# First full kernel: four conditional residual layers, hand-synchronised over five engines as a pipeline over batches

A Trainium2 kernel in raw Bass, reviewed for correctness before it was run.

## The reference

~~~python
import numpy as np
import jax
import jax.numpy as jnp
def _softmax(x, axis=-1):
    return jax.nn.softmax(x, axis=axis)
def _gelu(x):
    return jax.nn.gelu(x, approximate=True)
def _silu(x):
    return jax.nn.silu(x)
def _sigmoid(x):
    return jax.nn.sigmoid(x)
def _layernorm(x, axis=-1, eps=1e-05):
    m = jnp.mean(x, axis=axis, keepdims=True)
    v = jnp.var(x, axis=axis, keepdims=True)
    return (x - m) / jnp.sqrt(v + eps)
def _scatter_add(tgt, idx, src, axis=0):
    return tgt.at[idx].add(src)
def _segment_sum(src, seg, n):
    return jax.ops.segment_sum(src, seg, n)
kernel_name = 'mk_cond_resid_d4_seqx_r2_4bebe5'
def setup_inputs(seed: int=0):
    np.random.seed(seed)
    _w = jnp.asarray
    def _rec_inputs():
        import jax
        import jax.numpy as jnp
        _rk = jax.random.key(seed)
        x = -0.000125 + 0.9999 * jax.random.normal(jax.random.fold_in(_rk, 1), (32, 128, 2048), jnp.float32)
        _lenS = 128 - jax.random.randint(jax.random.fold_in(_rk, 7), (32,), 0, max(1, 128 // 4) + 1, jnp.int32)
        _lenS2 = 128 - jax.random.randint(jax.random.fold_in(_rk, 8), (32,), 0, max(1, 128 // 4) + 1, jnp.int32)
        cond_128 = 0.0061147 + 1.02565 * jax.random.normal(jax.random.fold_in(_rk, 11), (32, 128), jnp.float32)
        fside_S_0 = -0.022604 + 0.987366 * jax.random.normal(jax.random.fold_in(_rk, 12), (128,), jnp.float32)
        return (x, cond_128, fside_S_0)
    x, cond_128, fside_S_0 = _rec_inputs()
    def _L0_cond_setup():
        import jax, jax.numpy as jnp
        import numpy as np
        K = 8
        T = 1.0
        D_EMBD = 128
        IN_C = 128
        OUT_C = 128
        BS = 32
        H = 2048
        HID = 128
        key = jax.random.key(seed)
        ks = jax.random.split(key, 10)
        s = lambda fan_in: 1.0 / np.sqrt(fan_in)
        return {'x': jax.random.normal(ks[0], (BS, IN_C, H), dtype=jnp.float32), 'embedding': jax.random.normal(ks[1], (BS, D_EMBD), dtype=jnp.float32), 'W0': jax.random.normal(ks[2], (D_EMBD, HID), dtype=jnp.float32) * s(D_EMBD), 'b0': jnp.zeros((HID,), dtype=jnp.float32), 'W1': jax.random.normal(ks[3], (HID, HID), dtype=jnp.float32) * s(HID), 'b1': jnp.zeros((HID,), dtype=jnp.float32), 'W2': jax.random.normal(ks[4], (HID, K), dtype=jnp.float32) * s(HID), 'b2': jnp.zeros((K,), dtype=jnp.float32), 'weight': jax.random.normal(ks[5], (K, OUT_C, IN_C, 1), dtype=jnp.float32) * s(IN_C), 'bias_k': jax.random.normal(ks[6], (K, OUT_C), dtype=jnp.float32) * 0.1}
    _L0_cond_all = _L0_cond_setup()
    _L0_cond_in = {k: v for k, v in _L0_cond_all.items() if k in ('W0', 'b0', 'W1', 'b1', 'W2', 'b2', 'weight', 'bias_k')}
    del _L0_cond_all
    def _L1_cond_setup():
        import jax, jax.numpy as jnp
        import numpy as np
        from jax import lax
        N, C_IN, L = (32, 128, 2048)
        C_OUT, K, GROUPS = (128, 9, 4)
        C_DIM, PAD, STRIDE = (128, 4, 1)
        key = jax.random.key(seed)
        k1, k2, k3, k4, k5 = jax.random.split(key, 5)
        x = jax.random.normal(k1, (N, C_IN, L), dtype=jnp.float32)
        c = jax.random.normal(k2, (N, C_DIM), dtype=jnp.float32)
        weight = jax.random.normal(k3, (C_OUT, C_IN // GROUPS, K), dtype=jnp.float32)
        c_weight = jax.random.normal(k4, (C_OUT, C_DIM), dtype=jnp.float32)
        bias = jax.random.normal(k5, (C_OUT,), dtype=jnp.float32)
        return {'x': x, 'c': c, 'weight': weight, 'c_weight': c_weight, 'bias': bias}
    _L1_cond_all = _L1_cond_setup()
    _L1_cond_in = {k: v for k, v in _L1_cond_all.items() if k in ('weight', 'c_weight')}
    del _L1_cond_all
    def _L2_cond_setup():
        import jax, jax.numpy as jnp
        import numpy as np
        K = 8
        T = 1.0
        D_EMBD = 128
        IN_C = 128
        OUT_C = 128
        BS = 32
        H = 2048
        HID = 128
        key = jax.random.key(seed)
        ks = jax.random.split(key, 10)
        s = lambda fan_in: 1.0 / np.sqrt(fan_in)
        return {'x': jax.random.normal(ks[0], (BS, IN_C, H), dtype=jnp.float32), 'embedding': jax.random.normal(ks[1], (BS, D_EMBD), dtype=jnp.float32), 'W0': jax.random.normal(ks[2], (D_EMBD, HID), dtype=jnp.float32) * s(D_EMBD), 'b0': jnp.zeros((HID,), dtype=jnp.float32), 'W1': jax.random.normal(ks[3], (HID, HID), dtype=jnp.float32) * s(HID), 'b1': jnp.zeros((HID,), dtype=jnp.float32), 'W2': jax.random.normal(ks[4], (HID, K), dtype=jnp.float32) * s(HID), 'b2': jnp.zeros((K,), dtype=jnp.float32), 'weight': jax.random.normal(ks[5], (K, OUT_C, IN_C, 1), dtype=jnp.float32) * s(IN_C), 'bias_k': jax.random.normal(ks[6], (K, OUT_C), dtype=jnp.float32) * 0.1}
    _L2_cond_all = _L2_cond_setup()
    _L2_cond_in = {k: v for k, v in _L2_cond_all.items() if k in ('W0', 'b0', 'W1', 'b1', 'W2', 'b2', 'weight', 'bias_k')}
    del _L2_cond_all
    def _L3_cond_setup():
        import jax, jax.numpy as jnp
        import numpy as np
        K = 8
        T = 1.0
        D_EMBD = 128
        IN_C = 128
        OUT_C = 128
        BS = 32
        H = 2048
        HID = 128
        key = jax.random.key(seed)
        ks = jax.random.split(key, 10)
        s = lambda fan_in: 1.0 / np.sqrt(fan_in)
        return {'x': jax.random.normal(ks[0], (BS, IN_C, H), dtype=jnp.float32), 'embedding': jax.random.normal(ks[1], (BS, D_EMBD), dtype=jnp.float32), 'W0': jax.random.normal(ks[2], (D_EMBD, HID), dtype=jnp.float32) * s(D_EMBD), 'b0': jnp.zeros((HID,), dtype=jnp.float32), 'W1': jax.random.normal(ks[3], (HID, HID), dtype=jnp.float32) * s(HID), 'b1': jnp.zeros((HID,), dtype=jnp.float32), 'W2': jax.random.normal(ks[4], (HID, K), dtype=jnp.float32) * s(HID), 'b2': jnp.zeros((K,), dtype=jnp.float32), 'weight': jax.random.normal(ks[5], (K, OUT_C, IN_C, 1), dtype=jnp.float32) * s(IN_C), 'bias_k': jax.random.normal(ks[6], (K, OUT_C), dtype=jnp.float32) * 0.1}
    _L3_cond_all = _L3_cond_setup()
    _L3_cond_in = {k: v for k, v in _L3_cond_all.items() if k in ('W0', 'b0', 'W1', 'b1', 'W2', 'b2', 'weight', 'bias_k')}
    del _L3_cond_all
    return {'x': x, 'cond_128': cond_128, 'fside_S_0': fside_S_0, 'L0_cond_W0': _L0_cond_in['W0'], 'L0_cond_b0': _L0_cond_in['b0'], 'L0_cond_W1': _L0_cond_in['W1'], 'L0_cond_b1': _L0_cond_in['b1'], 'L0_cond_W2': _L0_cond_in['W2'], 'L0_cond_b2': _L0_cond_in['b2'], 'L0_cond_weight': _L0_cond_in['weight'], 'L0_cond_bias_k': _L0_cond_in['bias_k'], 'L1_cond_weight': _L1_cond_in['weight'], 'L1_cond_c_weight': _L1_cond_in['c_weight'], 'L2_cond_W0': _L2_cond_in['W0'], 'L2_cond_b0': _L2_cond_in['b0'], 'L2_cond_W1': _L2_cond_in['W1'], 'L2_cond_b1': _L2_cond_in['b1'], 'L2_cond_W2': _L2_cond_in['W2'], 'L2_cond_b2': _L2_cond_in['b2'], 'L2_cond_weight': _L2_cond_in['weight'], 'L2_cond_bias_k': _L2_cond_in['bias_k'], 'L3_cond_W0': _L3_cond_in['W0'], 'L3_cond_b0': _L3_cond_in['b0'], 'L3_cond_W1': _L3_cond_in['W1'], 'L3_cond_b1': _L3_cond_in['b1'], 'L3_cond_W2': _L3_cond_in['W2'], 'L3_cond_b2': _L3_cond_in['b2'], 'L3_cond_weight': _L3_cond_in['weight'], 'L3_cond_bias_k': _L3_cond_in['bias_k']}
def reference(x, cond_128, fside_S_0, L0_cond_W0, L0_cond_b0, L0_cond_W1, L0_cond_b1, L0_cond_W2, L0_cond_b2, L0_cond_weight, L0_cond_bias_k, L1_cond_weight, L1_cond_c_weight, L2_cond_W0, L2_cond_b0, L2_cond_W1, L2_cond_b1, L2_cond_W2, L2_cond_b2, L2_cond_weight, L2_cond_bias_k, L3_cond_W0, L3_cond_b0, L3_cond_W1, L3_cond_b1, L3_cond_W2, L3_cond_b2, L3_cond_weight, L3_cond_bias_k):
    import jax
    import jax.numpy as jnp
    def _L0_cond_ref(x, embedding, W0, b0, W1, b1, W2, b2, weight, bias_k):
        import jax, jax.numpy as jnp
        import numpy as np
        K = 8
        T = 1.0
        D_EMBD = 128
        IN_C = 128
        OUT_C = 128
        BS = 32
        H = 2048
        HID = 128
        h = jax.nn.gelu(embedding @ W0 + b0, approximate=False)
        h = jax.nn.gelu(h @ W1 + b1, approximate=False)
        att = jax.nn.softmax((h @ W2 + b2) / T, axis=-1)
        agg_w = jnp.einsum('bk,koi->boi', att, weight[..., 0])
        agg_b = att @ bias_k
        out = jnp.einsum('boi,bih->boh', agg_w, x) + agg_b[:, :, None]
        return out
    def _L1_cond_ref(x, c, weight, c_weight, bias):
        import jax, jax.numpy as jnp
        import numpy as np
        from jax import lax
        N, C_IN, L = (32, 128, 2048)
        C_OUT, K, GROUPS = (128, 9, 4)
        C_DIM, PAD, STRIDE = (128, 4, 1)
        out = lax.conv_general_dilated(x, weight, window_strides=(STRIDE,), padding=[(PAD, PAD)], dimension_numbers=('NCH', 'OIH', 'NCH'), feature_group_count=GROUPS)
        ctx = jnp.einsum('nd,od->no', c, c_weight)
        out = out + ctx[:, :, None] + bias[None, :, None]
        return out
    def _L2_cond_ref(x, embedding, W0, b0, W1, b1, W2, b2, weight, bias_k):
        import jax, jax.numpy as jnp
        import numpy as np
        K = 8
        T = 1.0
        D_EMBD = 128
        IN_C = 128
        OUT_C = 128
        BS = 32
        H = 2048
        HID = 128
        h = jax.nn.gelu(embedding @ W0 + b0, approximate=False)
        h = jax.nn.gelu(h @ W1 + b1, approximate=False)
        att = jax.nn.softmax((h @ W2 + b2) / T, axis=-1)
        agg_w = jnp.einsum('bk,koi->boi', att, weight[..., 0])
        agg_b = att @ bias_k
        out = jnp.einsum('boi,bih->boh', agg_w, x) + agg_b[:, :, None]
        return out
    def _L3_cond_ref(x, embedding, W0, b0, W1, b1, W2, b2, weight, bias_k):
        import jax, jax.numpy as jnp
        import numpy as np
        K = 8
        T = 1.0
        D_EMBD = 128
        IN_C = 128
        OUT_C = 128
        BS = 32
        H = 2048
        HID = 128
        h = jax.nn.gelu(embedding @ W0 + b0, approximate=False)
        h = jax.nn.gelu(h @ W1 + b1, approximate=False)
        att = jax.nn.softmax((h @ W2 + b2) / T, axis=-1)
        agg_w = jnp.einsum('bk,koi->boi', att, weight[..., 0])
        agg_b = att @ bias_k
        out = jnp.einsum('boi,bih->boh', agg_w, x) + agg_b[:, :, None]
        return out
    x = x + _L0_cond_ref(x, cond_128, L0_cond_W0, L0_cond_b0, L0_cond_W1, L0_cond_b1, L0_cond_W2, L0_cond_b2, L0_cond_weight, L0_cond_bias_k)
    x = x + _L1_cond_ref(x, cond_128, L1_cond_weight, L1_cond_c_weight, fside_S_0)
    x = x + _L2_cond_ref(x, cond_128, L2_cond_W0, L2_cond_b0, L2_cond_W1, L2_cond_b1, L2_cond_W2, L2_cond_b2, L2_cond_weight, L2_cond_bias_k)
    x = x + _L3_cond_ref(x, cond_128, L3_cond_W0, L3_cond_b0, L3_cond_W1, L3_cond_b1, L3_cond_W2, L3_cond_b2, L3_cond_weight, L3_cond_bias_k)
    return x
_drawn_inputs = setup_inputs
def setup_inputs(seed=0):
    import zlib
    import numpy as np
    out = dict(_drawn_inputs(seed))
    spreads = {'L0_cond_b0': (0.0, 0.728),
     'L0_cond_b1': (0.0, 0.447),
     'L0_cond_b2': (0.0, 0.416),
     'L2_cond_b0': (0.0, 0.747),
     'L2_cond_b1': (0.0, 0.385),
     'L2_cond_b2': (0.0, 0.44),
     'L3_cond_b0': (0.0, 0.613),
     'L3_cond_b1': (0.0, 0.398),
     'L3_cond_b2': (0.0, 0.311)}
    factors = {'L2_cond_bias_k': 36.771, 'L3_cond_bias_k': 40.863}
    for name, (base, spread) in spreads.items():
        noise = np.random.default_rng([zlib.crc32(name.encode()), seed]).standard_normal(out[name].shape)
        drawn = base * np.exp(spread * noise) if base else spread * noise
        out[name] = jnp.asarray(drawn.astype(out[name].dtype))
    for name, factor in factors.items():
        out[name] = (out[name] * factor).astype(out[name].dtype)
    return out
~~~

## The kernel

A first version; none has passed the check yet.

The kernel computes the attention weights of the three mixture layers once, then runs the 32 batches through a software pipeline that spans several slots. Layer 0 writes a polyphase layout, so the 9-tap grouped convolution becomes three shifted dense matmuls. Layers 2 and 3 are fused into one 128x128 matrix and one bias column per batch. The convolution and the fused product split each operand into a high and a low float32r part, to keep close to fp32 accuracy. Every cross-engine hand-off is a counted semaphore, with the slot index turned into a wait value by `Slot.count` and `Slot.pairs`.

~~~python
from contextlib import ExitStack
import concourse.bass as bass
from concourse import mybir
F32 = mybir.dt.float32
F32R = mybir.dt.float32r
ALU = mybir.AluOpType
ACT = mybir.ActivationFunctionType
AX_X = mybir.AxisListType.X
P = 128
B = 32
L = 2048
K = 8
PH = 4
G = 4
CG = P // G
T = L // PH
TAPS = 9
SHIFTS = 3
NL = 3
DMA = 16
REMAPS = G * PH
FIRST, LAST = -2, B + 1
C_ATT0, C_ATT23, C_C0, C_D, C_C2, C_C3 = 0, K, 3 * K, 3 * K + G, 3 * K + 2 * G, 3 * K + 2 * G + 1
COLS = 3 * K + 2 * G + 2
ROWS = LAST - FIRST + 1
LOOP_FROM, LOOP_TO = 4, B - 3
ERF_P = [-2.72614225801306e-10, 2.77068142495902e-08, -2.10102402082508e-06, -5.69250639462346e-05,
         -7.34990630326855e-04, -2.95459980854025e-03, -1.60960333262415e-02]
ERF_Q = [-1.45660718464996e-05, -2.13374055278905e-04, -1.68282697438203e-03, -7.37332916720468e-03,
         -1.42647390514189e-02]
class Slot:
    def __init__(self, i, r):
        self.i, self.r = i, r
        self.known = isinstance(i, int)
    def count(self, per, ahead, extra):
        return self.i * (2 * per) + (per * (self.r + ahead) + extra)
    def pairs(self, per, ahead):
        return self.i * per + per * ((self.r + ahead) // 2)
    def parity(self, ahead):
        return (self.r + ahead) % 2
    def batch(self, ahead):
        return self.i * 2 + (self.r + ahead)
    def has(self, ahead):
        return not self.known or 0 <= 2 * self.i + self.r + ahead < B
def wait(eng, semaphore, value):
    if not isinstance(value, int) or value > 0:
        eng.wait_ge(semaphore, value)
def run_slots(eng, body):
    for b in range(FIRST, LOOP_FROM):
        body(Slot(b // 2, b % 2))
    with eng.Fori(LOOP_FROM // 2, (LOOP_TO + 1) // 2) as i:
        body(Slot(i, 0))
        body(Slot(i, 1))
    for b in range(LOOP_TO + 1, LAST + 1):
        body(Slot(b // 2, b % 2))
def cond_resid_kernel(nc, x, cond_t, w0, w1, w2, b0, b1, b2, mix, bias0, bias2, bias3, conv, c_weight,
                      fside, eye, out):
    with ExitStack() as ctx:
        def sb(name, shape, dt=F32):
            return ctx.enter_context(nc.sbuf_tensor(name, shape, dt))
        def sem(name):
            return ctx.enter_context(nc.semaphore(name))
        cond_sb = sb("cond_sb", [P, B])
        w0_sb = sb("w0_sb", [P, NL, P])
        w1_sb = sb("w1_sb", [P, NL, P])
        w2_sb = sb("w2_sb", [P, NL, K])
        b0_sb = sb("b0_sb", [P, NL])
        b1_sb = sb("b1_sb", [P, NL])
        b2_sb = sb("b2_sb", [1, NL * K])
        mix_sb = sb("mix_sb", [P, NL, K, P])
        bias0_sb = sb("bias0_sb", [K, G, P])
        bias2_sb = sb("bias2_sb", [K, P])
        bias3_sb = sb("bias3_sb", [K, P])
        cw_sb = sb("cw_sb", [P, G, P])
        fside_sb = sb("fside_sb", [1, G, P])
        eye_sb = sb("eye_sb", [P, P])
        ones_sb = sb("ones_sb", [B, P])
        conv_f = sb("conv_f", [P, G, SHIFTS, P])
        conv_hi = sb("conv_hi", [P, G, SHIFTS, P], F32R)
        conv_lo = sb("conv_lo", [P, G, SHIFTS, P], F32R)
        pre = sb("pre", [P, NL, B])
        arg = sb("arg", [P, NL, B])
        sq = sb("sq", [P, NL, B])
        num = sb("num", [P, NL, B])
        den = sb("den", [P, NL, B])
        hid0 = sb("hid0", [P, NL, B])
        hid1 = sb("hid1", [P, NL, B])
        lmax = sb("lmax", [B, NL])
        lsub = sb("lsub", [B, NL, K])
        lexp = sb("lexp", [B, NL, K])
        lsum = sb("lsum", [B, NL])
        linv = sb("linv", [B, NL])
        att = sb("att", [B, NL, K])
        att_diag = sb("att_diag", [B, NL, B, K])
        att_t = sb("att_t", [K, NL, B])
        table = sb("table", [P, ROWS, COLS])
        cur = [sb(f"cur{j}", [P, COLS]) for j in range(2)]
        a0 = [sb(f"a0_{j}", [P, P]) for j in range(2)]
        a2 = [sb(f"a2_{j}", [P, P]) for j in range(2)]
        a3 = [sb(f"a3_{j}", [P, P]) for j in range(2)]
        m_hi = [sb(f"m_hi{j}", [P, P], F32R) for j in range(2)]
        m_lo = [sb(f"m_lo{j}", [P, P], F32R) for j in range(2)]
        e_col = [sb(f"e_col{j}", [P, 1]) for j in range(2)]
        x_sb = [sb(f"x_sb{j}", [P, PH, T]) for j in range(2)]
        x1_hi = [sb(f"x1_hi{j}", [P, G, T + 2], F32R) for j in range(2)]
        x1_lo = [sb(f"x1_lo{j}", [P, G, T + 2], F32R) for j in range(2)]
        x2_poly = [sb(f"x2_poly{j}", [P, G, T]) for j in range(2)]
        x2_chan = [sb(f"x2_chan{j}", [P, PH, T]) for j in range(2)]
        x2_hi = [sb(f"x2_hi{j}", [P, PH, T], F32R) for j in range(2)]
        x2_lo = [sb(f"x2_lo{j}", [P, PH, T], F32R) for j in range(2)]
        y_sb = [sb(f"y_sb{j}", [P, PH, T]) for j in range(2)]
        def bank(name):
            return ctx.enter_context(nc.psum_tensor(name, [P, 512], F32))
        l0_ps = [bank(f"l0_ps{j}") for j in range(2)]
        cv_ps = [bank(f"cv_ps{j}") for j in range(2)]
        y_ps = [bank(f"y_ps{j}") for j in range(2)]
        m_ps = bank("m_ps")
        net_ps = bank("net_ps")
        net_loaded = sem("net_loaded")
        mix_loaded = sem("mix_loaded")
        bias_loaded = sem("bias_loaded")
        conv_loaded = sem("conv_loaded")
        x_loaded = [sem(f"x_loaded{j}") for j in range(2)]
        remapped = [sem(f"remapped{j}") for j in range(2)]
        stored = [sem(f"stored{j}") for j in range(2)]
        ones_set = sem("ones_set")
        setup_step = sem("setup_step")
        setup_pe = sem("setup_pe")
        exp_done = sem("exp_done")
        att_in_table = sem("att_in_table")
        bias_in_table = sem("bias_in_table")
        zero_cols = sem("zero_cols")
        conv_split = sem("conv_split")
        cur_set = sem("cur_set")
        mixed0 = sem("mixed0")
        mixed23 = sem("mixed23")
        l0_done = sem("l0_done")
        x1_hi_done = sem("x1_hi_done")
        x1_lo_done = sem("x1_lo_done")
        conv_done = sem("conv_done")
        x2_done = sem("x2_done")
        x2_hi_done = sem("x2_hi_done")
        x2_lo_done = sem("x2_lo_done")
        m_done = sem("m_done")
        m_hi_done = sem("m_hi_done")
        m_lo_done = sem("m_lo_done")
        y_done = sem("y_done")
        y_out = sem("y_out")
        block = ctx.enter_context(nc.Block())
        @block.sync
        def _(sp):
            for dst, src in ((cond_sb, cond_t), (w0_sb, w0), (b0_sb, b0), (w1_sb, w1), (b1_sb, b1), (w2_sb, w2),
                             (b2_sb, b2)):
                sp.dma_start(dst[:], src).then_inc(net_loaded, DMA)
            sp.dma_start(eye_sb[:], eye).then_inc(mix_loaded, DMA)
            sp.dma_start(mix_sb[:], mix).then_inc(mix_loaded, DMA)
            for dst, src in ((bias0_sb, bias0), (bias2_sb, bias2), (bias3_sb, bias3), (cw_sb, c_weight),
                             (fside_sb, fside)):
                sp.dma_start(dst[:], src).then_inc(bias_loaded, DMA)
            def slot(s):
                if s.has(2):
                    wait(sp, l0_done, s.count(G, 0, G))
                    sp.dma_start(x_sb[s.parity(2)][:], x[bass.ds(s.batch(2), 1)].rearrange(
                        "b c q t -> c (b q) t")).then_inc(x_loaded[s.parity(2)], DMA)
                if s.known and 2 * s.i + s.r == FIRST:
                    sp.dma_start(conv_f[:], conv).then_inc(conv_loaded, DMA)
                if s.has(-3):
                    wait(sp, y_out, s.count(PH, -3, PH))
                    sp.dma_start(out[bass.ds(s.batch(-3), 1)].rearrange("b c q t -> c (b q) t"),
                                 y_sb[s.parity(-3)][:]).then_inc(stored[s.parity(-3)], DMA)
                if s.has(0):
                    j = s.parity(0)
                    for g in range(G):
                        wait(sp, x2_done, s.count(G, 0, g + 1))
                        for p in range(PH):
                            sp.dma_start(x2_chan[j][CG * g:CG * (g + 1), p, :],
                                         x2_poly[j][CG * p:CG * (p + 1), g, :]).then_inc(remapped[j], DMA)
            run_slots(sp, slot)
            s = Slot((LAST + 1) // 2, (LAST + 1) % 2)
            sp.wait_ge(y_out, PH * B)
            sp.dma_start(out[B - 1], y_sb[s.parity(-3)][:]).then_inc(stored[s.parity(-3)], DMA)
            for j in range(2):
                sp.wait_ge(stored[j], DMA * (B // 2))
        @block.tensor
        def _(pe):
            pe.wait_ge(net_loaded, 7 * DMA)
            for n in range(NL):
                mm = pe.matmul(net_ps[:, B * n:B * (n + 1)], w0_sb[:, n, :], cond_sb[:], start=True, stop=True)
            mm.then_inc(setup_pe, 1)
            pe.wait_ge(setup_step, HID0)
            for n in range(NL):
                mm = pe.matmul(m_ps[:, B * n:B * (n + 1)], w1_sb[:, n, :], hid0[:, n, :], start=True, stop=True)
            mm.then_inc(setup_pe, 1)
            pe.wait_ge(ones_set, 1)
            pe.matmul(net_ps[0:B, 128:128 + NL * K], ones_sb[0:1, 0:B], b2_sb[:], start=True, stop=False,
                      skip_group_check=True)
            pe.wait_ge(setup_step, HID1)
            for n in range(NL):
                mm = pe.matmul(net_ps[0:B, 128 + K * n:128 + K * (n + 1)], hid1[:, n, :], w2_sb[:, n, :],
                               start=False, stop=True, skip_group_check=True)
            mm.then_inc(setup_pe, 1)
            pe.wait_ge(setup_step, DIAG)
            for n, ps in enumerate((l0_ps[0], l0_ps[1], cv_ps[0])):
                mm = pe.matmul(ps[:, 0:B * K], ones_sb[:], att_diag[:, n].rearrange("a b k -> a (b k)"),
                               start=True, stop=True)
            mm.then_inc(setup_pe, 1)
            pe.wait_ge(mix_loaded, 2 * DMA)
            for n in range(NL):
                mm = pe.transpose(m_ps[0:K, 128 + B * n:128 + B * (n + 1)], att[:, n, :], eye_sb[0:B, 0:B])
            mm.then_inc(setup_pe, 1)
            pe.wait_ge(bias_loaded, 5 * DMA)
            for g in range(G):
                pe.matmul(y_ps[1][:, B * g:B * (g + 1)], cw_sb[:, g, :], cond_sb[:], start=True, stop=False)
                mm = pe.matmul(y_ps[1][:, B * g:B * (g + 1)], fside_sb[:, g, :], ones_sb[0:1, 0:B],
                               start=False, stop=True)
            pe.wait_ge(setup_step, ATT_T)
            for g in range(G):
                pe.matmul(y_ps[0][:, B * g:B * (g + 1)], bias0_sb[:, g, :], att_t[:, 0, :], start=True, stop=True)
            pe.matmul(y_ps[0][:, B * G:B * (G + 1)], bias2_sb[:], att_t[:, 1, :], start=True, stop=True)
            mm = pe.matmul(y_ps[0][:, B * (G + 1):B * (G + 2)], bias3_sb[:], att_t[:, 2, :], start=True, stop=True)
            mm.then_inc(setup_pe, 1)
            def layer0(s, g):
                if g == 0:
                    pe.wait_ge(x_loaded[s.parity(1)], s.pairs(DMA, 3))
                    pe.wait_ge(mixed0, s.count(K, 1, K))
                wait(pe, x1_lo_done, s.count(G, 1, g - 1))
                for q in range(PH):
                    mm = pe.matmul(l0_ps[g % 2][CG * q:CG * (q + 1), 0:T], a0[s.parity(1)][:, CG * g:CG * (g + 1)],
                                   x_sb[s.parity(1)][:, q, :], start=True, stop=True)
                mm.then_inc(l0_done, 1)
            def convolve(s, g):
                j = s.parity(0)
                pe.wait_ge(x1_lo_done, s.count(G, 0, g + 1))
                if s.known and 2 * s.i + s.r == 0 and g == 0:
                    pe.wait_ge(conv_split, 2)
                    pe.wait_ge(zero_cols, 4)
                wait(pe, x2_done, s.count(G, 0, g - 1))
                n = 0
                for sh in range(SHIFTS):
                    for w, a in ((conv_hi, x1_hi), (conv_lo, x1_hi), (conv_hi, x1_lo)):
                        mm = pe.matmul(cv_ps[g % 2][:, 0:T], w[:, g, sh, :], a[j][:, g, sh:sh + T],
                                       start=(n == 0), stop=(n == 3 * SHIFTS - 1))
                        n += 1
                mm.then_inc(conv_done, 1)
            def product(s):
                j = s.parity(-2)
                pe.wait_ge(cur_set, s.count(1, 0, 3))
                pe.wait_ge(mixed23, s.count(2 * K, -2, 2 * K))
                wait(pe, m_lo_done, s.count(1, -2, 0))
                pe.matmul(m_ps[:, 0:P], a2[j][:], a3[j][:], start=True, stop=True)
                pe.matmul(m_ps[:, P:P + 1], a3[j][:], cur[s.parity(0)][:, C_C2:C_C2 + 1],
                          start=True, stop=True).then_inc(m_done, 1)
            def output(s, p):
                j = s.parity(-2)
                if p == 0:
                    pe.wait_ge(m_lo_done, s.count(1, -2, 1))
                pe.wait_ge(x2_lo_done, s.count(PH, -2, p + 1))
                wait(pe, y_out, s.count(PH, -2, p - 1))
                for n, (w, a) in enumerate(((m_hi, x2_hi), (m_lo, x2_hi), (m_hi, x2_lo))):
                    mm = pe.matmul(y_ps[p % 2][:, 0:T], w[j][:], a[j][:, p, :], start=(n == 0), stop=(n == 2))
                mm.then_inc(y_done, 1)
            def slot(s):
                if s.has(-2):
                    product(s)
                for g in range(G):
                    if s.has(1):
                        layer0(s, g)
                    if s.has(0):
                        convolve(s, g)
                    if s.has(-2):
                        output(s, g)
            run_slots(pe, slot)
        @block.scalar
        def _(act):
            act.wait_ge(setup_step, LSUB)
            nc.scalar.activation(lexp[:], lsub[:], ACT.Exp).then_inc(exp_done, 1)
            def split(s, p):
                j = s.parity(-1)
                if p == 0:
                    act.wait_ge(remapped[j], s.pairs(DMA * REMAPS, 1))
                wait(act, y_done, s.count(PH, -3, p + 1))
                nc.scalar.activation(x2_hi[j][:, p, :], x2_chan[j][:, p, :], ACT.Identity).then_inc(x2_hi_done, 1)
            def slot(s):
                c = cur[s.parity(0)]
                act.wait_ge(cur_set, s.count(1, 0, 3))
                if s.has(-2):
                    j = s.parity(-2)
                    act.wait_ge(m_done, s.count(1, -2, 1))
                    wait(act, y_done, s.count(PH, -4, PH))
                    nc.scalar.activation(m_hi[j][:], m_ps[:, 0:P], ACT.Identity).then_inc(m_hi_done, 1)
                for g in range(G):
                    if s.has(1):
                        act.wait_ge(l0_done, s.count(G, 1, g + 1))
                        wait(act, conv_done, s.count(G, -1, g + 1))
                        nc.scalar.activation(x1_hi[s.parity(1)][:, g, 1:T + 1], l0_ps[g % 2][:, 0:T], ACT.Identity,
                                             bias=c[:, C_C0 + g:C_C0 + g + 1]).then_inc(x1_hi_done, 1)
                    if s.has(-1) and g > 0:
                        split(s, g - 1)
                    if s.has(0):
                        j = s.parity(0)
                        act.wait_ge(conv_done, s.count(G, 0, g + 1))
                        if g == 0:
                            wait(act, remapped[j], s.pairs(DMA * REMAPS, 0))
                            wait(act, x2_lo_done, s.count(PH, -2, PH))
                        nc.scalar.activation(x2_poly[j][:, g, :], cv_ps[g % 2][:, 0:T], ACT.Identity,
                                             bias=c[:, C_D + g:C_D + g + 1]).then_inc(x2_done, 1)
                    if s.has(-2):
                        j = s.parity(-2)
                        act.wait_ge(y_done, s.count(PH, -2, g + 1))
                        if g == 0:
                            act.wait_ge(m_lo_done, s.count(1, -2, 1))
                            wait(act, stored[j], s.pairs(DMA, -2))
                        nc.scalar.activation(y_sb[j][:, g, :], y_ps[g % 2][:, 0:T], ACT.Identity,
                                             bias=e_col[j][:, 0:1]).then_inc(y_out, 1)
                if s.has(-1):
                    split(s, PH - 1)
            run_slots(act, slot)
        @block.gpsimd
        def _(pool):
            nc.gpsimd.memset(ones_sb[:], 1.0).then_inc(ones_set, 1)
            for j in range(2):
                for buf in (x1_hi[j], x1_lo[j]):
                    nc.gpsimd.memset(buf[:, :, 0:T + 2:T + 1].bitcast(F32), 0.0).then_inc(zero_cols, 1)
            def set_cur(s, ahead):
                if s.known and 2 * s.i + s.r + ahead == FIRST + 1:
                    pool.wait_ge(bias_in_table, 4)
                if s.has(ahead - 1):
                    wait(pool, x1_lo_done, s.count(G, ahead - 1, G))
                if s.has(ahead - 2):
                    wait(pool, x2_done, s.count(G, ahead - 2, G))
                if s.has(ahead):
                    wait(pool, mixed0, s.count(K, ahead, K))
                if s.has(ahead - 3):
                    wait(pool, mixed23, s.count(2 * K, ahead - 3, 2 * K))
                if s.has(ahead - 4):
                    wait(pool, m_lo_done, s.count(1, ahead - 4, 1))
                row = s.batch(ahead - FIRST)
                nc.gpsimd.tensor_copy(cur[s.parity(ahead)][:].rearrange("p (a c) -> p a c", a=1),
                                      table[:, bass.ds(row, 1), :]).then_inc(cur_set, 1)
            pool.wait_ge(att_in_table, 3)
            nc.gpsimd.tensor_copy(cur[FIRST % 2][:], table[:, 0, :]).then_inc(cur_set, 1)
            def slot(s):
                if not s.known or 2 * s.i + s.r < LAST:
                    set_cur(s, 1)
                if s.has(-1):
                    j = s.parity(-1)
                    for p in range(PH):
                        pool.wait_ge(x2_hi_done, s.count(PH, -1, p + 1))
                        if p == 0:
                            pool.wait_ge(remapped[j], s.pairs(DMA * REMAPS, 1))
                        wait(pool, y_done, s.count(PH, -3, p + 1))
                        nc.gpsimd.tensor_tensor(x2_lo[j][:, p, :], x2_chan[j][:, p, :], x2_hi[j][:, p, :].bitcast(F32),
                                                ALU.subtract).then_inc(x2_lo_done, 1)
            run_slots(pool, slot)
        @block.vector
        def _(dve):
            steps = [0]
            def step(ins):
                steps[0] += 1
                ins.then_inc(setup_step, 1)
                dve.wait_ge(setup_step, steps[0])
            def gelu(ps, bias, to):
                for n in range(NL):
                    ins = nc.vector.tensor_scalar(pre[:, n, :], ps[:, B * n:B * (n + 1)], bias[:, n:n + 1], None, ALU.add)
                    ins.then_inc(setup_step, 1)
                    steps[0] += 1
                dve.wait_ge(setup_step, steps[0])
                step(nc.vector.tensor_scalar(arg[:], pre[:], 0.7071067811865476, 4.0, ALU.mult, ALU.min))
                step(nc.vector.tensor_scalar(arg[:], arg[:], -4.0, None, ALU.max))
                step(nc.vector.tensor_tensor(sq[:], arg[:], arg[:], ALU.mult))
                step(nc.vector.tensor_scalar(num[:], sq[:], ERF_P[0], ERF_P[1], ALU.mult, ALU.add))
                step(nc.vector.tensor_scalar(den[:], sq[:], ERF_Q[0], ERF_Q[1], ALU.mult, ALU.add))
                step(nc.vector.tensor_tensor(num[:], num[:], sq[:], ALU.mult))
                for c in ERF_P[2:-1]:
                    step(nc.vector.scalar_tensor_tensor(out=num[:], in0=num[:], scalar=c, in1=sq[:], op0=ALU.add,
                                                        op1=ALU.mult))
                step(nc.vector.scalar_tensor_tensor(out=num[:], in0=num[:], scalar=ERF_P[-1], in1=arg[:], op0=ALU.add,
                                                    op1=ALU.mult))
                step(nc.vector.tensor_tensor(den[:], den[:], sq[:], ALU.mult))
                for c in ERF_Q[2:-1]:
                    step(nc.vector.scalar_tensor_tensor(out=den[:], in0=den[:], scalar=c, in1=sq[:], op0=ALU.add,
                                                        op1=ALU.mult))
                step(nc.vector.tensor_scalar(den[:], den[:], ERF_Q[-1], None, ALU.add))
                step(nc.vector.reciprocal(den[:], den[:]))
                step(nc.vector.tensor_tensor(num[:], num[:], den[:], ALU.mult))
                step(nc.vector.tensor_scalar(num[:], num[:], 1.0, 0.5, ALU.add, ALU.mult))
                step(nc.vector.tensor_tensor(to[:], num[:], pre[:], ALU.mult))
            step(nc.vector.memset(table[:], 0.0))
            dve.wait_ge(net_loaded, 7 * DMA)
            dve.wait_ge(setup_pe, 1)
            gelu(net_ps, b0_sb, hid0)
            assert steps[0] == HID0
            dve.wait_ge(setup_pe, 2)
            gelu(m_ps, b1_sb, hid1)
            assert steps[0] == HID1
            dve.wait_ge(setup_pe, 3)
            logits = net_ps[0:B, 128:128 + NL * K].rearrange("b (n k) -> b n k", n=NL)
            step(nc.vector.tensor_reduce(lmax[:], logits, AX_X, ALU.max))
            step(nc.vector.tensor_tensor(lsub[:], logits, lmax[:].unsqueeze(2).to_broadcast([B, NL, K]), ALU.subtract))
            assert steps[0] == LSUB
            dve.wait_ge(exp_done, 1)
            step(nc.vector.tensor_reduce(lsum[:], lexp[:], AX_X, ALU.add))
            step(nc.vector.reciprocal(linv[:], lsum[:]))
            step(nc.vector.tensor_tensor(att[:], lexp[:], linv[:].unsqueeze(2).to_broadcast([B, NL, K]), ALU.mult))
            dve.wait_ge(mix_loaded, 2 * DMA)
            for n in range(NL):
                step(nc.vector.tensor_tensor(att_diag[:, n], att[:, n, :].unsqueeze(1).to_broadcast([B, B, K]),
                                             eye_sb[0:B, 0:B].unsqueeze(2).to_broadcast([B, B, K]), ALU.mult))
            assert steps[0] == DIAG
            dve.wait_ge(setup_pe, 4)
            for ps, row, col in ((l0_ps[0], 0, C_ATT0), (l0_ps[1], 3, C_ATT23), (cv_ps[0], 3, C_ATT23 + K)):
                nc.vector.tensor_copy(table[:, row:row + B, col:col + K],
                                      ps[:, 0:B * K].rearrange("p (b k) -> p b k", b=B)).then_inc(att_in_table, 1)
            def mix_step(s, ahead, layer, k, to, done):
                col = {0: C_ATT0, 1: C_ATT23, 2: C_ATT23 + K}[layer] + k
                nc.vector.scalar_tensor_tensor(out=to[:], in0=mix_sb[:, layer, k, :],
                                               scalar=cur[s.parity(0)][:, col:col + 1],
                                               in1=eye_sb[:] if k == 0 else to[:], op0=ALU.mult,
                                               op1=ALU.add).then_inc(done, 1)
            def mix_a0(s, k):
                if k == 0:
                    wait(dve, l0_done, s.count(G, 0, G))
                else:
                    dve.wait_ge(mixed0, s.count(K, 2, k))
                mix_step(s, 2, 0, k, a0[s.parity(2)], mixed0)
            def mix_a23(s, k):
                if k == 0:
                    wait(dve, m_done, s.count(1, -3, 1))
                else:
                    dve.wait_ge(mixed23, s.count(2 * K, -1, 2 * k))
                mix_step(s, -1, 1, k, a2[s.parity(-1)], mixed23)
                mix_step(s, -1, 2, k, a3[s.parity(-1)], mixed23)
            def slot(s):
                c = cur[s.parity(0)]
                dve.wait_ge(cur_set, s.count(1, 0, 3))
                if s.has(-2):
                    j = s.parity(-2)
                    dve.wait_ge(m_hi_done, s.count(1, -2, 1))
                    wait(dve, y_out, s.count(PH, -4, PH))
                    nc.vector.tensor_tensor(m_lo[j][:], m_ps[:, 0:P], m_hi[j][:].bitcast(F32), ALU.subtract)
                    nc.vector.tensor_tensor(e_col[j][:], m_ps[:, P:P + 1], c[:, C_C3:C_C3 + 1],
                                            ALU.add).then_inc(m_lo_done, 1)
                for g in range(G):
                    if s.has(1):
                        j = s.parity(1)
                        dve.wait_ge(x1_hi_done, s.count(G, 1, g + 1))
                        nc.vector.scalar_tensor_tensor(out=x1_lo[j][:, g, 1:T + 1], in0=l0_ps[g % 2][:, 0:T],
                                                       scalar=c[:, C_C0 + g:C_C0 + g + 1],
                                                       in1=x1_hi[j][:, g, 1:T + 1].bitcast(F32), op0=ALU.add,
                                                       op1=ALU.subtract).then_inc(x1_lo_done, 1)
                    for k in (2 * g, 2 * g + 1):
                        if s.has(2):
                            mix_a0(s, k)
                        if s.has(-1):
                            mix_a23(s, k)
            slots = []
            def first_then_setup(s):
                slot(s)
                if s.known and 2 * s.i + s.r == FIRST:
                    dve.wait_ge(setup_pe, 5)
                    step(nc.vector.tensor_copy(att_t[:], m_ps[0:K, 128:128 + NL * B].rearrange("k (n b) -> k n b", n=NL)))
                    assert steps[0] == ATT_T
                    dve.wait_ge(setup_pe, 6)
                    for ps, row, col, first, n in ((y_ps[0], 1, C_C0, 0, G), (y_ps[1], 2, C_D, 0, G),
                                                   (y_ps[0], 4, C_C2, G, 1), (y_ps[0], 4, C_C3, G + 1, 1)):
                        nc.vector.tensor_copy(
                            table[:, row:row + B, col:col + n].rearrange("p b g -> p g b"),
                            ps[:, B * first:B * (first + n)].rearrange("p (g b) -> p g b", g=n)).then_inc(bias_in_table, 1)
                if s.known and 2 * s.i + s.r == FIRST + 1:
                    dve.wait_ge(conv_loaded, DMA)
                    for g in range(G):
                        step(nc.vector.tensor_tensor(conv_f[:, g, 1, :], conv_f[:, g, 1, :], eye_sb[:], ALU.add))
                    nc.vector.tensor_copy(conv_hi[:], conv_f[:]).then_inc(conv_split, 1)
                    dve.wait_ge(conv_split, 1)
                    nc.vector.tensor_tensor(conv_lo[:], conv_f[:], conv_hi[:].bitcast(F32),
                                            ALU.subtract).then_inc(conv_split, 1)
            run_slots(dve, first_then_setup)
GELU_STEPS = 3 + 3 + 2 + 1 + (len(ERF_P) - 3) + 1 + 1 + (len(ERF_Q) - 3) + 1 + 4
HID0 = 1 + GELU_STEPS
HID1 = HID0 + GELU_STEPS
LSUB = HID1 + 2
DIAG = LSUB + 3 + NL
ATT_T = DIAG + 1
_INS = ["x", "cond_t", "w0", "w1", "w2", "b0", "b1", "b2", "mix", "bias0", "bias2", "bias3", "conv", "c_weight",
        "fside", "eye"]
def kernel(**inputs):
    import numpy as np
    import concourse.bacc as bacc
    from concourse.bass_utils import run_bass_kernel_spmd
    a = {n: np.asarray(v) for n, v in inputs.items()}
    layers = ("L0", "L2", "L3")
    def stack(name, axis):
        return np.stack([a[f"{n}_cond_{name}"] for n in layers], axis=axis)
    taps = a["L1_cond_weight"].reshape(G, CG, CG, TAPS)
    conv = np.zeros((PH, CG, G, SHIFTS, PH, CG), np.float32)
    for s in range(SHIFTS):
        for q in range(PH):
            for p in range(PH):
                k = 4 * (s - 1) + q - p + TAPS // 2
                if 0 <= k < TAPS:
                    conv[q, :, :, s, p, :] = taps[:, :, :, k].transpose(2, 0, 1)
    def by_phase(m):
        m = m.reshape(m.shape[0], G, 1, CG)
        return np.broadcast_to(m, (m.shape[0], G, PH, CG)).reshape(m.shape[0], G, P)
    w = [a[f"{n}_cond_weight"][..., 0] for n in layers]
    laid = {
        "x": a["x"].reshape(B, P, T, PH).transpose(0, 1, 3, 2),
        "cond_t": a["cond_128"].T,
        "w0": stack("W0", 1), "w1": stack("W1", 1), "w2": stack("W2", 1),
        "b0": stack("b0", 1), "b1": stack("b1", 1), "b2": stack("b2", 0).reshape(1, NL * K),
        "mix": np.stack([w[0].transpose(2, 0, 1), w[1].transpose(1, 0, 2), w[2].transpose(2, 0, 1)], axis=1),
        "bias0": by_phase(a["L0_cond_bias_k"]), "bias2": a["L2_cond_bias_k"], "bias3": a["L3_cond_bias_k"],
        "conv": conv.reshape(P, G, SHIFTS, P),
        "c_weight": by_phase(a["L1_cond_c_weight"].T),
        "fside": by_phase(a["fside_S_0"].reshape(1, P)),
        "eye": np.eye(P, dtype=np.float32),
    }
    nc = bacc.Bacc("TRN2", target_bir_lowering=False, num_devices=1)
    arrays, args = {}, []
    for name in _INS:
        v = np.ascontiguousarray(laid[name])
        arrays[f"in_{name}_dram"] = v
        args.append(nc.dram_tensor(f"in_{name}_dram", v.shape, mybir.dt.from_np(v.dtype), kind="ExternalInput").ap())
    args.append(nc.dram_tensor("out_dram", (B, P, PH, T), F32, kind="ExternalOutput").ap())
    cond_resid_kernel(nc, *args)
    got = run_bass_kernel_spmd(nc, [arrays], core_ids=[0]).results[0]["out_dram"]
    return np.ascontiguousarray(got.transpose(0, 1, 3, 2)).reshape(B, P, L)
~~~

## The check

The check is the build for the chip, then a run in the instruction-level simulator with its race detector on. The run must end, and the outputs must be finite and agree with the reference within bounds. The ways it can end:

A. it passes
B. a data race: two accesses to the same memory (SBUF, PSUM or DRAM) that nothing orders, a PSUM bank conflict among them
C. a semaphore race: a wait that different increments can meet, or an increment or clear that is not ordered with a wait and can change what the wait sees
D. deadlock or hang: instructions wait on each other for ever, whether the build finds the cycle, the simulator stops, or the run times out
E. NaN or inf turns up in an output or on the way
F. wrong values: finite, but they differ from the reference by more than the check allows
G. a read of memory that was never written or still holds another tile's data, or an access out of bounds
H. the build refuses the kernel: no space, an operand or instruction that the hardware rules do not allow, or a check of the builder such as low-precision accumulation
I. the chip stops the program with an error

## The review, before the run

**Wait arithmetic.** `count(per, ahead, extra)` equals per·(b+ahead)+extra, and `pairs` equals per·floor((b+ahead)/2). The loop covers b=4..29, where every `has` is true and every wait value is positive. Each compute semaphore has one producing engine.

**Setup counts.** One gelu is 3+3+2+1+4+1+1+2+1+4 = 22 steps, so HID0=23. LSUB, DIAG and ATT_T match the `step` calls. The DVE runs slot -2 before `att_t`, and that slot needs only `cur_set`≥1, which follows `att_in_table`=3. PE enters its slots after `setup_pe` 6. No cycle.

**cur and table.** Slot b reads row b+2, and row offsets 0, 3, 1, 2, 4 give batches b+2, b-1, b+1, b, b-2 as used. The memset covers the unused cells. Before overwriting `cur`, Pool waits on `x1_lo_done`, `x2_done`, `mixed0`, `mixed23` and `m_lo_done` of slot b-1, which covers its PE, ACT and DVE readers. `cur_set` reaches 1+35=36, what slot 33 needs.

**PSUM.** Eight banks are allocated, all that exist.
- `l0_ps`: ACT reads, then DVE after `x1_hi_done`. PE rewrites after `x1_lo_done`≥4(b+1)+g-1, so use g-2 is finished.
- `cv_ps` and `y_ps` are held by `x2_done` and `y_out` in the same way.
- `m_ps`: ACT, then DVE, then PE behind `m_lo_done`.
- Setup reads of these banks precede `mixed0` or `mixed23` in DVE order, and PE waits on those.
- A `start=True` beside finished columns clears bits, not data. The logits accumulate onto columns the b2 matmul has just written.

**SBUF reuse.**
- `x_sb` waits `l0_done` of batch b.
- `x1_hi`/`x1_lo` wait `conv_done` of b-1, same group.
- `x2_poly` waits all 256 counts of `remapped`; `x2_chan` is held by `x2_lo_done` of b-2 through `x2_done`.
- `x2_hi`/`x2_lo` wait `y_done` of b-3.
- `m_lo` and `e_col` wait `y_out` of b-4; `y_sb` waits `stored`.
- `a0` waits `l0_done`; `a2`/`a3` wait `m_done`.
- In-place mix steps wait for their own previous increment.

**DMA semaphores.** Shared ones are waited only at full totals: 7·16, 2·16, 5·16 and 256 per remap. The next batch on one parity cannot issue before the earlier count has been consumed. `stored` ends at 256 each.

**Deadlock.** Slot b needs slot b-1 work, earlier groups of the same slot, or same-slot hand-offs such as PE to ACT to DVE within a group. SP's store wait refers to ACT slot b-1, so remaps are not blocked in a circle. The last slots and the final store of batch 31 have parity 1 as needed.

**Indices.** k=4(s-1)+q-p+4 covers all nine taps. Zero columns 0 and 513 are set in all four padded buffers and waited with `zero_cols`≥4. `a2` is [mid,in] and `a3` is [mid,out], so `m_ps` is the transposed product that the output matmul needs. The identity enters `a0`, `a2`, `a3` and the centre shift once each.

**Space.** About 190,300 bytes per partition, below the roughly 208 KiB that the Trainium skill's SBUF page gives as usable.

**Numerics.** The erf rational and Horner order are right, with clamping at ±4. Hi/lo drops only lo·lo. Layer 0, which writes 32-partition column tiles, stays in plain F32.

**Least trusted.** The float32r operands deserve the least trust: the padding is written as `.bitcast(F32)`, and Pool writes an F32R output with `tensor_tensor`. A build rule on who may produce a float32r operand would hit here. Next come register-valued waits, and the `(b q)` merge over a dynamic slice of size 1. No data hazard was found.

A 0.63, B 0.08, C 0.02, D 0.03, E 0.01, F 0.07, G 0.02, H 0.13, I 0.01

Forecast: A

## The result

The version passed the check.

## Why

The version passed the build and the simulated run with its race detector on, and the values were within bounds. No earlier try and no run with a part left out is shown, so each slip below is argued from the code and was not run.

**PSUM bank reuse.** `layer0` alternates two banks and waits `wait(pe, x1_lo_done, s.count(G, 1, g - 1))`. Its use number is 4(b+1)+g. The previous use of that bank is two lower, and when it ends the count stands at 4(b+1)+g-1. The DVE reads after `x1_hi_done`, so this one count covers ACT's read too. With `g - 2`, PE could write a bank that the DVE still reads. `cv_ps` and `y_ps` follow the same form with `x2_done` and `y_out`.

**A shared bank in setup.** The b2 matmul writes columns 128 to 151 of `net_ps`, the bank whose columns 0 to 95 the first `gelu` reads, and just before it PE waits only on `ones_set`. It is safe because PE has already waited for `HID0`, the last step of that `gelu`.

**`x2_chan`.** The SP remaps overwrite it, and the wait in front of them is on `x2_done` alone. Pool may still be reading batch b-2 from the same buffer. The link is in ACT: `wait(act, x2_lo_done, s.count(PH, -2, PH))` stands before the first `x2_poly` write of batch b, so `x2_done` cannot reach 4b+1 earlier. Pool sets `cur` before its `x2_lo` work in a slot, so `cur_set` does not replace this wait. Without the line, the remap DMA and Pool's read would be unordered.

**Counts of `remapped`.** Each batch adds 16·16 = 256 on its parity, and readers wait only for full multiples of 256. Batch b+2 cannot add to the count before Pool has passed its wait for batch b, because of the same `x2_lo_done` line.

**`cur`.** Pool writes once before its slots and then in the 35 slots -2 to 32, which gives 36. Slot b waits for b+3, so slot 33 waits for 36. `set_cur` in slot b overwrites the buffer used in slot b-1. Its waits cover that slot's DVE, PE and ACT readers.

**A write without its own increment.** `m_lo` has no `then_inc`; only the `e_col` instruction after it raises `m_lo_done`. PE relies on DVE order for `m_lo`; ACT waits on the same count for `e_col`, which carries the increment itself. The check accepted it.

**Logits.** The b2 matmul has `start=True` over all 24 columns, and the three that follow have `start=False`. The Trainium skill's page "PSUM — Partial Sum Buffer" says a first matmul clears flags, not data, and later ones add where the flag is set. `start=True` on each of the three would have dropped b2 from the logits.

**Layout.** The tap index 4(s-1)+q-p+4 is input position minus output position plus the padding of four. Columns 0 and 513 of the four x1 buffers are zeroed, and ACT and the DVE write only 1 to 512. The layer-0 bias therefore never enters the convolution's padding.

**float32r.** The build accepted operands made by ACT, the DVE and Pool, with the padding zeroed through `.bitcast(F32)`.

The evidence does not settle how close the values came to the bound, nor which of several overlapping waits are needed. For example, ACT's `remapped` wait before `x2_poly` has the same value as the one in `split` a slot earlier.

## On a chip

The Trainium skill's page "VectorE: DVE Perf Modes" says that the drain after a Vector instruction is not a data-visibility fence, so the uncounted `m_lo` write handed over by the increment on `e_col` is worth a test on a chip. Nothing shown compares the simulator's float32r rounding with the chip's, or shows a run under the chip's own timing.

## The review in hindsight

The forecast was right. What decided it was turning the waits into batch numbers, above all "use g-2 is finished" for the PSUM banks, and following `x2_chan` through two hops: "held by `x2_lo_done` of b-2 through `x2_done`".

There are two real gaps. The review lists `m_lo` and `e_col` only for reuse. It does not say that `m_lo` has no increment and reaches PE through the next DVE instruction. It also says the next batch on one parity "cannot issue before the earlier count has been consumed" without naming the line that makes it so for `remapped`, which is ACT's `x2_lo_done` wait. Neither gap changed the result.

The largest doubt, 0.13 on a build refusal, with the float32r operands named first, was reasonable since no rule on their producers was shown. The build accepted them.

## What to carry to other kernels

In a hand-synchronised pipeline, write each wait as a use number and compare it with the last use of the same buffer or bank; an alternating pair needs use n-2 finished by all its readers. Where a DMA waits on a semaphore that does not name the buffer's last reader, find the line in between that carries the order, and treat it as load-bearing. When many DMAs share a semaphore, wait only for full totals, and check that the next round cannot add to the count early.
